# A change to a kernel

A Trainium2 kernel in raw Bass. Each change is traced through the code before it is run; then its result is given, and at the end why.

## The kernel

This version passes the check below. Parts that the changes do not touch are left out, as marked.

~~~python
from contextlib import ExitStack
import concourse.bass as bass
from concourse import mybir
ALU = mybir.AluOpType
ACT = mybir.ActivationFunctionType
F32 = mybir.dt.float32
BF16 = mybir.dt.bfloat16
F32R = mybir.dt.float32r
AX_X = mybir.AxisListType.X
P = 128
H = 16
DH = P // H
N = 256
TB = N // P
# ... lines 15 to 30 left out
BIG = 1e15
TINY = 1e-15
DEN_MIN = 1e-6
C_IDENT, C_MASK, C_ZSUM, C_LAST, C_SEL, C_WIDTH = 0, P, 2 * P, 3 * P, 4 * P, 4 * P + PAIRS * P
R_BP, R_EB, R_B2, R_WIDTH = 0, P, P + E, 2 * P + E
ROWS = 32
def after(engine, semaphore, count):
    if isinstance(count, int) and count <= 0:
        return
    engine.wait_ge(semaphore, count)
# ... lines 41 to 47 left out
    def sb(self, name, shape, dt=F32):
        return self.stack.enter_context(self.nc.sbuf_tensor(name, shape, dt))
# ... lines 50 to 53 left out
def load_and_fold(nc, io, keep, tiles):
    with ExitStack() as stack:
# ... lines 56 to 71 left out
        bank = [m.ps(f"prep{i}", [P, 512]) for i in range(4)]
# ... lines 73 to 78 left out
        def transposes(sources, dst, parts=P):
# ... lines 80 to 90 left out
        for rows, pair in ((gate_rows, keep.gateT), (up_rows, keep.upT)):
# ... lines 92 to 108 left out
        with nc.Block() as block:
# ... lines 110 to 171 left out
            def _(dve):
# ... lines 173 to 177 left out
                for n, (parts, cols, items, dst) in enumerate(jobs):
# ... lines 179 to 182 left out
                    if isinstance(dst, tuple):
# ... lines 184 to 188 left out
                        ins = nc.vector.scalar_tensor_tensor(out=lo, in0=src, scalar=scale, in1=hi, op0=ALU.mult,
                                                             op1=ALU.subtract)
                    else:
                        if len(dst.shape) == 3:
                            src = src.rearrange("p (a b) -> p a b", a=dst.shape[1])
                        if n < H // 4:
                            src, dst = src[:, :, 0:P - 1], dst[:, :, 0:P - 1]
                        ins = nc.vector.tensor_copy(dst, src)
                    ins.then_inc(bank_read[i], 1)
# ... lines 198 to 230 left out
def causal_attention(nc, keep, batches):
    pairs = batches // 2
    PT = 2 * TB
    W2 = 2 * N
    GH = 4
# ... lines 236 to 242 stand in the diff
    with ExitStack() as stack:
        m = Names(nc, stack)
        xh = m.sb("xh0", [P, PT, P])
        xTs = m.sb("xTs0", [P, W2])
# ... lines 247 to 254 left out
        pT = m.sb("pT", [P, 2, GH, 3, P])
# ... lines 256 to 263 left out
        o_ps = m.ps("o_ps0", [P, 512])
        misc = m.ps("misc0", [P, 512])
# ... lines 266 to 268 left out
        v_ready, v_done = m.sem("v_ready"), m.sem("v_done")
        g_ready, g_taken, g_rounded, g_split = m.sem("g_ready"), m.sem("g_taken"), m.sem("g_rounded"), m.sem("g_split")
        s_ready, max_done, exp_done = m.sem("s_ready"), m.sem("max_done"), m.sem("exp_done")
        p_turned, pT_done, pv_done = m.sem("p_turned"), m.sem("pT_done"), m.sem("pv_done")
        o_copied, o_turned, rec_done, attn_done = m.sem("o_copied"), m.sem("o_turned"), m.sem("rec_done"), m.sem("attn_done")
        attn_turned, attnT_done, proj_ready, res_done = m.sem("attn_turned"), m.sem("attnT_done"), m.sem("proj_ready"), m.sem("res_done")
        def heads_of(s):
            kind = s % 3
            return slice(0, GH) if kind == 0 else slice(2 * kind - 2, 2 * kind)
        def at_lag(p, s, lag):
            return (p, s - lag) if s >= lag else (p - 1, s - lag + SLOTS)
# ... lines 280 to 285 left out
        def pe_turn_x(pe, p):
            pe.wait_ge(xh_done, (p + 1) * PT)
            after(pe, res_done, p - 1)
            for t in range(PT):
                last = nc.tensor.transpose(misc[:, t * P:(t + 1) * P], xh[:, t, :], keep.ident)
            last.then_inc(xh_turned, 1)
# ... lines 292 to 303 left out
        def pe_scores(pe, p, s, i):
            k = p * SLOTS + s
            u, kind = divmod(s, 3)
            g, a = divmod(u, 2)
            gb, q = g % 2, a * TB + (kind > 0)
            if a == 0 and kind == 0:
                pe.wait_ge(g_split, p * H + (g + 1) * GH)
# ... lines 311 to 324 left out
        def pe_turn(pe, p, s):
            k = p * SLOTS + s
            pe.wait_ge(exp_done, k + 1)
            after(pe, pT_done, k - 1)
# ... lines 329 to 348 stand in the diff
            pe.wait_ge(o_copied, (p + 1) * GROUPS)
            pe.wait_ge(v_done, makes)
            after(pe, attn_done, p * PT + t)
            for g in range(GROUPS):
                last = nc.tensor.transpose(misc[:, g * P:(g + 1) * P], o[:, t // TB, g, t % TB * P:(t % TB + 1) * P],
                                           keep.ident)
            last.then_inc(o_turned, 1)
# ... lines 356 to 360 left out
        def pe_project(pe, p):
            pe.wait_ge(attnT_done, p + 1)
# ... lines 363 to 366 left out
        def act_xT(act, p):
            act.wait_ge(xh_turned, p + 1)
            after(act, v_ready, p)
            after(act, x_split, p)
# ... lines 371 to 377 stand in the diff
            act.wait_ge(g_ready, p * H + h + 1)
            after(act, g_split, p * H + h - 1)
            nc.scalar.copy(g_all[:, h % 2, :], g_ps[:, :]).then_inc(g_taken, 1)
        def act_exp(act, p, s):
            k, kind = p * SLOTS + s, s % 3
            act.wait_ge(max_done, k + 1)
            after(act, p_turned, k - 2)
            for q in range(4 if kind == 0 else 2):
                at = slice(q, q + 1) if kind == 0 else slice(2 * q, 2 * q + 2)
# ... lines 387 to 390 left out
        def act_attnT(act, p):
            act.wait_ge(attn_turned, p + 1)
            after(act, proj_ready, p)
            nc.scalar.copy(attnT[:, :], misc[:, :]).then_inc(attnT_done, 1)
# ... lines 395 to 404 left out
        def pool_add_bias(pool, p):
            pool.wait_ge(xh_done, (p + 1) * PT)
            xs = keep.x[:, bass.ds(p * PT, PT), :]
            nc.gpsimd.tensor_tensor(xs, xs, keep.biases[:, R_BP:R_BP + P].unsqueeze(1).to_broadcast([P, PT, P]),
                                    ALU.add).then_inc(bp_added, 1)
# ... lines 410 to 418 left out
        def dve_norm(dve, p):
            after(dve, xh_turned, p)
            for t in range(PT):
                n = p * PT + t
                nc.vector.tensor_scalar(xh[:, t, 0:P - 1], keep.x[:, n, 0:P - 1], keep.mv[:, n, 0:1], keep.rstd_col(n),
                                        ALU.subtract, ALU.mult).then_inc(xh_done, 1)
        def dve_max(dve, p, s):
            k, kind = p * SLOTS + s, s % 3
            dve.wait_ge(s_ready, k + 1)
            after(dve, exp_done, k - 2)
            heads = GH if kind == 0 else 2
            nc.vector.tensor_reduce(nmax[:, kind, 0:heads], s_ps[kind][:, :].rearrange("p (h n) -> p h n", h=heads),
                                    AX_X, ALU.max, negate=True).then_inc(max_done, 1)
# ... lines 432 to 444 stand in the diff
            dve.wait_ge(o_turned, p * PT + t + 1)
            by_head = misc[:, :].rearrange("p (h r) -> p h r", h=H)
            nc.vector.reciprocal(rec[:, t, :], by_head[:, :, DH]).then_inc(rec_done, 1)
            dve.wait_ge(rec_done, p * PT + t + 1)
            after(dve, attn_turned, p)
            nc.vector.tensor_tensor(attn[:, t, :].rearrange("p (h e) -> p h e", h=H), by_head[:, :, 0:DH],
                                    rec[:, t, :].unsqueeze(2).to_broadcast([P, H, DH]), ALU.mult
                                    ).then_inc(attn_done, 1)
        def dve_residual(dve, p):
            dve.wait_ge(proj_ready, p + 1)
            dve.wait_ge(bp_added, p + 1)
            xs = keep.x[:, bass.ds(p * PT, PT), :]
            nc.vector.tensor_tensor(xs, misc[:, :].rearrange("p (t d) -> p t d", t=PT), xs, ALU.add
                                    ).then_inc(res_done, 1)
        def dve_stats(dve, p):
            dve.wait_ge(res_done, p + 1)
            for t in range(PT):
                nc.vector.bn_stats(keep.stats[:, p * PT + t, :], keep.x[:, p * PT + t, :])
        def over_turns(engine, body):
            turns = pairs // 2
            def turn(r, first, last):
                for i in range(2):
                    body(2 * r + i, i, first and i == 0, last and i == 1)
# ... lines 468 to 473 left out
        END = pairs - 1
        with nc.Block() as block:
            @block.tensor
            def _(pe):
# ... lines 478 to 482 left out
                def body(p, i, first, last):
                    for s in range(SLOTS):
                        pe_scores(pe, p, s, i)
                        f = fold_in(p, s)
                        if f and not (last and s >= SLOTS - 6):
# ... lines 488 to 495 stand in the diff
                            if s == ATTN_AT:
                                pe_turn_attn(pe, p - 1)
                            if s == PROJECT_AT:
                                pe_project(pe, p - 1)
                        if not last:
                            if s == XTURN_AT:
                                pe_turn_x(pe, p + 1)
# ... lines 503 to 513 stand in the diff
                pe_project(pe, END)
            @block.scalar
            def _(act):
                act_xT(act, 0)
# ... lines 518 to 536 left out
            def _(pool):
                nc.gpsimd.memset(xh[:, :, P - 1:P], 1.0).then_inc(set_up, 1)
                nc.gpsimd.memset(ones[:, :], 1.0).then_inc(cleared, 1)
                nc.gpsimd.memset(v[:, :, :, :, DH:ROWS], 0.0).then_inc(cleared, 1)
                pool.wait_ge(cleared, 2)
                nc.gpsimd.memset(v[:, :, :, :, DH:VW], 1.0).then_inc(set_up, 2)
# ... lines 543 to 558 left out
            def _(dve):
                dve_norm(dve, 0)
                def body(p, i, first, last):
                    for s in range(SLOTS):
                        dve_max(dve, p, s)
# ... lines 564 to 570 stand in the diff
                            if BACK_AT <= s < BACK_AT + PT:
                                dve_normalise(dve, p - 1, s - BACK_AT)
                            if s == PROJECT_AT:
                                dve_residual(dve, p - 1)
# ... lines 575 to 593 left out
def route(nc, keep, wide, tiles):
    pairs = tiles // (2 * TC)
    with ExitStack() as stack:
# ... lines 597 to 617 left out
        with nc.Block() as block:
# ... lines 619 to 640 left out
                def body(p, first):
                    for i in range(2):
                        c = 2 * p + i
                        act.wait_ge(xh_turned, c + 1)
                        if not first:
                            act.wait_ge(l_ready, c - 1)
                        nc.scalar.copy(xTs[:, i, :], x_ps[i][:, :]).then_inc(xTs_done, 1)
                        act.wait_ge(xTs_done, c + 1)
                        nc.scalar.copy(wide.xT[:, c, :], xTs[:, i, :]).then_inc(xT_done, 1)
# ... lines 650 to 653 left out
            def _(dve):
# ... lines 655 to 694 left out
                def ranks(values, rank, test, width):
                    for e in range(width):
                        ins = v.memset(rank[:, :, e:e + 1], float(width - 1 - e))
# ... lines 698 to 725 left out
def experts(nc, keep, wide, tiles):
    pairs = tiles // (2 * TC)
    chunks = 2 * pairs
    with ExitStack() as stack:
# ... lines 730 to 746 left out
        down_done, res_done = m.sem("down_done"), m.sem("res_done2")
        with nc.Block() as block:
# ... lines 749 to 822 left out
            def _(dve):
# ... lines 824 to 832 left out
                def residual(c):
                    dve.wait_ge(down_done, (c + 1) * BLOCKS)
                    nc.vector.tensor_tensor(keep.x[:, bass.ds(c * TC, TC), :],
                                            y_ps[:, :].rearrange("p (t d) -> p t d", t=TC),
                                            keep.x[:, bass.ds(c * TC, TC), :], ALU.add).then_inc(res_done, 1)
# ... lines 838 to 840 left out
                def body(p, first):
                    for i in range(2):
                        c = 2 * p + i
                        for j in range(BLOCKS):
# ... lines 845 to 857 left out
                            if j == 2 and not (first and i == 0):
                                dve.wait_ge(res_done, c)
                            if j < PAIRS:
                                nc.vector.tensor_tensor(gated[:, q, :], u_ps[q][:, :], act_g[:, q, :],
                                                        ALU.mult).then_inc(gated_done, 1)
                                dve.wait_ge(gated_done, c * PAIRS + j + 1)
                                dve.wait_ge(w_ready, c * PAIRS + j + 1)
                                nc.vector.tensor_tensor(inter[:, q, :], w_ps[q][:, :], gated[:, q, :],
                                                        ALU.mult).then_inc(inter_done, 1)
                            else:
                                nc.vector.tensor_tensor(inter[:, q, :], u_ps[q][:, :], act_g[:, q, :],
                                                        ALU.mult).then_inc(inter_done, 1)
# ... lines 870 to 875 left out
                dve.wait_ge(res_done, chunks)
                statistics(chunks - 1)
def hyperbolic_attention(nc, keep, batches):
    GROUP = 4
    GROUPS = H // GROUP
    HP = H // 2
    PITCH = 64
    DROWS = 3 * DH + 4
    IROW, IROWS = 32, 6
# ... lines 885 to 900 stand in the diff
        sides = m.sb("sides", [P, 2, TB, 2, H])
        signs = m.sb("signs", [P, 2, TB, 2, H])
# ... lines 903 to 917 stand in the diff
        r_ps = [m.ps(f"r_ps{n}", [P, 512]) for n in range(2)]
        misc = m.ps("misc3", [P, 512])
        S_ = m.sem
        zeroed, v_cleared = S_("zeroed"), S_("v_cleared")
        xh_done, xh_turned, xT_done, qkv_ready = S_("xh_done3"), S_("xh_turned3"), S_("xT_done3"), S_("qkv_ready")
        hi_done, qkv_taken = S_("hi_done"), S_("qkv_taken")
# ... lines 924 to 943 stand in the diff
                last = nc.tensor.transpose(misc[:, j * P:(j + 1) * P], xh[:, j, :], keep.ident)
            last.then_inc(xh_turned, 1)
        def pe_qkv(pe, b, j):
# ... lines 947 to 952 stand in the diff
            if p == 0:
                pe.wait_ge(rows_done, b + 1)
            after(pe, rowsT_done[p % 2], b * (HP // 2) + p // 2)
            for side in range(2):
                for j in range(TB):
                    at = (side * TB + j) * P
# ... lines 959 to 965 stand in the diff
            for j in range(TB):
                for ps, r0, n in ((d_ps, 0, DROWS), (i_ps, IROW, IROWS)):
# ... lines 968 to 987 stand in the diff
            pe.wait_ge(o_copied, (b + 1) * 2)
            pe.wait_ge(hi_done, users * TB)
            pe.wait_ge(qkv_taken, users * TB)
            after(pe, attn_done, b * TB + j)
            for g in range(GROUPS):
                last = nc.tensor.transpose(misc[:, g * P:(g + 1) * P], o[:, i, g, j * P:(j + 1) * P], keep.ident)
            last.then_inc(o_turned, 1)
# ... lines 995 to 999 left out
        def pe_project(pe, b):
            pe.wait_ge(attnT_done, b + 1)
# ... lines 1002 to 1005 left out
        def act_xT(act, b):
            act.wait_ge(xh_turned, b + 1)
            after(act, qkv_ready, b * TB)
            nc.scalar.copy(xTs[:, :], misc[:, 0:N]).then_inc(xT_done, 1)
        def act_hi(act, b, j):
# ... lines 1011 to 1013 left out
            by_head = lambda n: misc[:, n * P:(n + 1) * P].rearrange("p (h e) -> p h e", h=H)
            twice = lambda n: by_head(n).unsqueeze(2).to_broadcast([P, H, 2, DH])
            first = rows[:, 0, j, :, 0:2 * DH].rearrange("p h (n e) -> p h n e", n=2)
            apart = rows[:, 1, j, :, 0:4 * DH].rearrange("p h (n e) -> p h n e", n=2)[:, :, :, 0:DH]
# ... lines 1018 to 1032 stand in the diff
            else:
                act.wait_ge(u_done, b * HP + p + 1)
                before = spare_user(b, p)
                after(act, sum_done, before[0] * HP + before[1] + 1)
                nc.scalar.activation(extra, pair, ACT.Sqrt, bias=1.0, scale=0.5)
# ... lines 1038 to 1044 stand in the diff
            act.wait_ge(ln_done, b * HP + p + 1)
            nc.scalar.activation(pair, pair, ACT.Exp, scale=-1.0 if whole else -2.0).then_inc(w_done, 1)
        def act_attnT(act, b):
            act.wait_ge(attn_turned, b + 1)
            after(act, proj_ready, b)
# ... lines 1050 to 1078 stand in the diff
                              sq[:, :, :].rearrange("p j (g e) -> p (j g) e", e=DH), AX_X, ALU.add).then_inc(norm2_done, 1)
            dve.wait_ge(norm2_done, b + 1)
            vec.tensor_scalar(gap[:, :, :, :], norm2[:, :, :, :], -1.0, 1.0, ALU.mult, ALU.add).then_inc(gap_done, 1)
            vec.tensor_scalar(rows[:, 0, :, :, NORM_Q], norm2[:, :, 0, :], 2.0, None, ALU.mult)
            vec.tensor_scalar(rows[:, 1, :, :, NORM_K], norm2[:, :, 1, :], 2.0, None, ALU.mult).then_inc(split_done, 1)
            dve.wait_ge(gap_done, b + 1)
            vec.tensor_scalar(sides[:, 0], gap[:, :, :, :], TINY, None, ALU.max)
            vec.tensor_scalar(sides[:, 1], gap[:, :, :, :], -1.0, TINY, ALU.mult, ALU.max).then_inc(sides_done, 1)
            vec.tensor_scalar(signs[:, 0], gap[:, :, :, :], 0.0, None, ALU.is_ge)
            vec.tensor_scalar(signs[:, 1], gap[:, :, :, :], 0.0, None, ALU.is_lt).then_inc(sides_done, 1)
# ... lines 1089 to 1093 left out
            vec.reciprocal(inverse[:, :, :, :, :], sides[:, :, :, :, :]).then_inc(inverse_done, 1)
        def dve_features_end(dve, b):
            vec = nc.vector
# ... lines 1097 to 1100 left out
            for a in range(2):
                ins = vec.scalar_tensor_tensor(out=far[:, a, :, :], in0=signs[:, 1 - a, :, 1, :], scalar=BIG,
                                               in1=inverse[:, a, :, 1, :], op0=ALU.mult, op1=ALU.add)
            ins.then_inc(far_done, 1)
            at = lambda side, n: rows[:, side, :, :, IROW + n:IROW + n + 4:3]
# ... lines 1106 to 1110 left out
            vec.tensor_copy(at(1, 0), there)
            vec.tensor_copy(at(1, 2), there).then_inc(inv_hi_done, 1)
            dve.wait_ge(inv_hi_done, b + 1)
            vec.tensor_tensor(at(0, 2), near, at(0, 0), ALU.subtract)
# ... lines 1115 to 1135 stand in the diff
            dve.wait_ge(o_turned, b * TB + j + 1)
            ov = misc[:, :].rearrange("p (h r) -> p h r", h=H)
            nc.vector.reciprocal(rec[:, j, :], ov[:, :, DH]).then_inc(rec_done, 1)
            dve.wait_ge(rec_done, b * TB + j + 1)
            after(dve, attn_turned, b)
            nc.vector.tensor_tensor(attn[:, j, :].rearrange("p (h e) -> p h e", h=H), ov[:, :, 0:DH],
                                    rec[:, j, :].unsqueeze(2).to_broadcast([P, H, DH]), ALU.mult
                                    ).then_inc(attn_done, 1)
        def dve_residual(dve, b):
            dve.wait_ge(proj_ready, b + 1)
            xs = keep.x[:, bass.ds(b * TB, TB), :]
            nc.vector.tensor_tensor(xs, misc[:, N:2 * N].rearrange("p (t d) -> p t d", t=TB), xs, ALU.add
                                    ).then_inc(res_done, 1)
        def dve_stats(dve, b):
            dve.wait_ge(res_done, b + 1)
# ... lines 1151 to 1310 stand in the diff
                    dve_stats(dve, b)
def mlp(nc, io, keep, y_dram, tiles):
    pairs = tiles // (2 * TC)
    chunks = 2 * pairs
    with ExitStack() as stack:
# ... lines 1316 to 1330 left out
        with nc.Block() as block:
            @block.tensor
            def _(pe):
                def turn(c, i):
                    pe.wait_ge(xh_done, (c + 1) * TC)
                    after(pe, xT_done, c)
                    for t in range(TC):
                        last = nc.tensor.transpose(x_ps[:, t * P:(t + 1) * P], xh[:, i, t, :], keep.ident)
                    last.then_inc(xh_turned, 1)
# ... lines 1340 to 1356 left out
                def body(p, first):
                    for i in range(2):
                        c = 2 * p + i
                        turn(c, i)
                        if not (first and i == 0):
                            down(c - 1, 1 - i)
                        up(c, i, first)
# ... lines 1364 to 1400 left out
                def body(p, first):
                    norm(2 * p, 0)
                    if not first:
                        finish(p - 1, 1, False)
                    norm(2 * p + 1, 1)
                    finish(p, 0, first)
# ... lines 1407 to 1413 left out
                def body(p, first):
                    for i in range(2):
                        c = 2 * p + i
                        sp.wait_ge(y_done, c + 1)
                        sp.dma_start(dram[:, bass.ds(c * TC, TC), :], y[:, i, :, :]).then_inc(stored[i], 16)
# ... lines 1419 to 1450 left out
def two_blocks(nc, io, out, batches, stop=9):
# ... lines 1452 to 1512 left out
~~~

## The check

Each version is built for the chip and then run in the instruction-level simulator with its race detector on. The run must end, and the outputs must be finite and agree with the reference within bounds. A version can fail by a data race, a semaphore race, a deadlock, NaN or inf, wrong values, a read of memory that it has not written, or a refusal by the build. The simulator fills memory that was never written with NaN and refuses most reads of bytes that still belong to an earlier tile.

## Change 1, to the kernel above

~~~diff
--- before.py
+++ after.py
@@ -236,7 +236,7 @@
     GROUPS = H // GH
     UNITS = 2 * GROUPS
     SLOTS = 3 * UNITS
-    TURN_LAG, VALUE_LAG = 2, 4
+    TURN_LAG, VALUE_LAG = 2, 6
     FOLD_AT = (0, 1, 2, 3)
     BACK_AT, ATTN_AT, PROJECT_AT = 5, 10, 12
     NORM_AT, XTURN_AT, VALUES_AT = 10, 14, 16
@@ -329,20 +329,19 @@
             for c in range(4):
                 last = nc.tensor.transpose(t_ps[s % 2][:, c * P:(c + 1) * P], prob[:, s % 3, c, :], keep.ident)
             last.then_inc(p_turned, 1)
-        def pe_values(pe, p, s, i):
-            u, kind = divmod(s, 3)
+        def pe_values(pe, p, u, i):
             g, a = divmod(u, 2)
-            pe.wait_ge(pT_done, p * SLOTS + s + 1)
-            if a == 0 and kind == 1:
+            pe.wait_ge(pT_done, p * SLOTS + 3 * u + 3)
+            if a == 0:
                 after(pe, o_copied, p * GROUPS + g)
                 if g == 0:
                     pe.wait_ge(v_done, p + 1)
-            for q in (2 * kind - 2, 2 * kind - 1):
-                out = o_ps[q * ROWS:(q + 1) * ROWS, a * N:(a + 1) * N]
-                h = g * GH + q
-                nc.tensor.matmul(out, v[:, i, a * TB, h, :], pT[:, u % 2, q, 0:2, :], start=True, stop=False,
-                                 skip_group_check=True)
-                last = nc.tensor.matmul(out[:, P:N], v[:, i, a * TB + 1, h, :], pT[:, u % 2, q, 2, :], start=False,
+            for q in range(GH):
+                nc.tensor.matmul(o_ps[q * ROWS:(q + 1) * ROWS, a * N:(a + 1) * N], v[:, i, a * TB, g * GH + q, :],
+                                 pT[:, u % 2, q, 0:2, :], start=True, stop=False, skip_group_check=True)
+            for q in range(GH):
+                last = nc.tensor.matmul(o_ps[q * ROWS:(q + 1) * ROWS, a * N + P:(a + 1) * N],
+                                        v[:, i, a * TB + 1, g * GH + q, :], pT[:, u % 2, q, 2, :], start=False,
                                         stop=True, skip_group_check=True)
             last.then_inc(pv_done, 1)
         def pe_turn_back(pe, p, t, makes):
@@ -371,7 +370,7 @@
             nc.scalar.copy(xTs[:, :], misc[:, :]).then_inc(xTs_done, 1)
         def act_values(act, p, i):
             act.wait_ge(v_ready, p + 1)
-            after(act, pv_done, (p - 1) * 2 * UNITS)
+            after(act, pv_done, (p - 1) * UNITS)
             nc.scalar.copy(v[:, i, :, :, 0:DH], misc[:, :].rearrange("p (t h e) -> p t h e", t=PT, h=H)
                            ).then_inc(v_done, 1)
         def act_fold(act, p, h):
@@ -432,13 +431,13 @@
         def dve_turned(dve, p, s):
             u, kind = divmod(s, 3)
             dve.wait_ge(p_turned, p * SLOTS + s + 1)
-            after(dve, pv_done, (p * UNITS + u - 1) * 2)
+            after(dve, pv_done, p * UNITS + u - 1)
             dst = pT[:, u % 2, :, 0, :] if kind == 0 else pT[:, u % 2, heads_of(s), 1:3, :]
             src = t_ps[s % 2][:, :]
             src = src.rearrange("p (h n) -> p h n", h=GH) if kind == 0 else src.rearrange("p (h c n) -> p h c n", h=2, c=2)
             nc.vector.tensor_copy(dst, src).then_inc(pT_done, 1)
         def dve_copy_o(dve, p, g):
-            dve.wait_ge(pv_done, (p * GROUPS + g + 1) * 4)
+            dve.wait_ge(pv_done, (p * GROUPS + g + 1) * 2)
             after(dve, o_turned, p * PT)
             nc.vector.tensor_copy(o[:, :, g, :], o_ps[:, :].rearrange("p (a n) -> p a n", a=2)).then_inc(o_copied, 1)
         def dve_normalise(dve, p, t):
@@ -488,8 +487,9 @@
                             pe_fold(pe, *f, i if s < SLOTS - 6 else 1 - i)
                         if s >= TURN_LAG or not first:
                             pe_turn(pe, *at_lag(p, s, TURN_LAG))
-                        if (s - VALUE_LAG) % 3 and (s >= VALUE_LAG or not first):
-                            pe_values(pe, *at_lag(p, s, VALUE_LAG), i if s >= VALUE_LAG else 1 - i)
+                        if s % 3 == 0 and (s >= VALUE_LAG or not first):
+                            done = at_lag(p, s, VALUE_LAG)
+                            pe_values(pe, done[0], done[1] // 3, i if s >= VALUE_LAG else 1 - i)
                         if not first:
                             if BACK_AT <= s < BACK_AT + PT:
                                 pe_turn_back(pe, p - 1, s - BACK_AT, p + 1)
@@ -503,11 +503,10 @@
                             if s == VALUES_AT:
                                 pe_make_values(pe, p + 1)
                 over_turns(pe, body)
-                for s in range(SLOTS - VALUE_LAG, SLOTS):
-                    if s >= SLOTS - TURN_LAG:
-                        pe_turn(pe, END, s)
-                    if s % 3:
-                        pe_values(pe, END, s, 1)
+                for s in range(SLOTS - TURN_LAG, SLOTS):
+                    pe_turn(pe, END, s)
+                for u in range(UNITS - 2, UNITS):
+                    pe_values(pe, END, u, 1)
                 for t in range(PT):
                     pe_turn_back(pe, END, t, pairs)
                 pe_turn_attn(pe, END)
@@ -564,7 +563,7 @@
                         if s >= TURN_LAG or not first:
                             dve_turned(dve, *at_lag(p, s, TURN_LAG))
                         lagged = s - VALUE_LAG
-                        if lagged % 6 == 5 and (lagged >= 0 or not first):
+                        if lagged % 6 == 3 and (lagged >= 0 or not first):
                             done = at_lag(p, s, VALUE_LAG)
                             dve_copy_o(dve, done[0], done[1] // 6)
                         if not first:
@@ -885,16 +884,17 @@
     NORM_Q, NORM_K = 3 * DH, 3 * DH + 2
     W2 = 2 * N
     SPARE = 6
-    PRODUCTS = (0, 1, 4, 6)
+    RING = 12
+    TURN = 3
+    PRODUCTS = (0, 1, 2, 6)
     ROWS_BY_VECTOR = (3, 5)
-    TURN_ROWS_AT = 4
+    EARLY_ROWS = 6
     VALUES_AT = (2, 3, 5, 6)
     BACK_AT, ATTN_AT, PROJECT_AT = 4, 6, 7
     with ExitStack() as stack:
         m = Names(nc, stack)
         xh = m.sb("xh3", [P, TB, P])
         xTs = m.sb("xTs3", [P, N])
-        vst = m.sb("vst", [P, TB, P])
         sq = m.sb("sq", [P, TB, 2 * P])
         norm2 = m.sb("norm2", [P, TB, 2, H])
         gap = m.sb("gap", [P, TB, 2, H])
@@ -903,15 +903,14 @@
         inverse = m.sb("inverse", [P, 2, TB, 2, H])
         far = m.sb("far", [P, 2, TB, H])
         rows = m.sb("rows", [P, 2, TB, H, PITCH], F32R)
-        rowsT = m.sb("rowsT", [P, HP, 2, N], F32R)
-        u = m.sb("u", [P, 2, HP, 2 * W2])
+        rowsT = m.sb("rowsT", [P, RING, 2, N], F32R)
+        u = m.sb("u", [P, RING, 2 * W2])
         spare = m.sb("spare", [P, SPARE, 2 * W2])
-        v = m.sb("v3", [P, 2, TB, H, ROWS])
-        o = m.sb("o3", [P, 2, GROUPS, N])
+        v = m.sb("v3", [P, TURN, TB, H, ROWS])
+        o = m.sb("o3", [P, TURN, GROUPS, N])
         rec = m.sb("rec3", [P, TB, H])
         attn = m.sb("attn3", [P, TB, P])
         attnT = m.sb("attnT3", [P, N])
-        one = m.sb("one3", [P, 1])
         d_ps = m.ps("d_ps", [P, 2 * W2])
         i_ps = m.ps("i_ps", [P, 2 * W2])
         o_ps = m.ps("o_ps3", [P, 512])
@@ -924,20 +923,21 @@
         norm2_done, split_done, gap_done = S_("norm2_done"), S_("split_done"), S_("gap_done")
         sides_done, inverse_done, masked_done, far_done = S_("sides_done"), S_("inverse_done"), S_("masked_done"), S_("far_done")
         inv_hi_done, rows_done, rows_turned, rowsT_done = S_("inv_hi_done"), S_("rows_done"), S_("rows_turned"), [S_(f"rowsT_done{n}") for n in range(2)]
-        v_done = S_("v_done3")
         pair_ready, dist_done, u_done = S_("pair_ready"), S_("dist_done"), S_("u_done")
         prod_done, root_done, sum_done, ln_done, w_done, pv_done = S_("prod_done"), S_("root_done"), S_("sum_done3"), S_("ln_done"), S_("w_done"), S_("pv_done3")
         o_copied, o_turned, rec_done, attn_done = S_("o_copied3"), S_("o_turned3"), S_("rec_done3"), S_("attn_done3")
         attn_turned, attnT_done, proj_ready, res_done = S_("attn_turned3"), S_("attnT_done3"), S_("proj_ready3"), S_("res_done3")
         def spare_user(b, p):
             return (b, p - SPARE) if p >= SPARE else (b - 1, p + SPARE if p + SPARE < HP else p)
+        def slot(i, p):
+            return (i * HP + p) % RING
         def next_pair(b, p, one_after):
             if p + 1 < HP:
                 return b, p + 1
             return (b + 1, 0) if one_after else None
         def pe_turn_x(pe, b):
             pe.wait_ge(xh_done, (b + 1) * TB)
-            after(pe, res_done, b - 3)
+            after(pe, attnT_done, b - 3)
             after(pe, hi_done, b * TB)
             after(pe, qkv_taken, b * TB)
             for j in range(TB):
@@ -947,6 +947,7 @@
             pe.wait_ge(xT_done, b + 1)
             after(pe, hi_done, b * TB + j)
             after(pe, qkv_taken, b * TB + j)
+            after(pe, res_done, b - 3)
             nc.tensor.matmul(misc[:, 0:3 * P], xTs[:, j * P:(j + 1) * P], keep.qkvoT[:, 0:3, :], start=True,
                              stop=True).then_inc(qkv_ready, 1)
         def pe_turn_rows(pe, b, p):
@@ -959,7 +960,7 @@
                     src = rows[:, side, j, 2 * p:2 * p + 2, :].rearrange("p h f -> p (h f)").bitcast(F32)
                     last = nc.tensor.transpose(r_ps[p % 2][:, at:at + P], src, keep.ident)
             last.then_inc(rows_turned, 1)
-        def pe_pairs(pe, b, p):
+        def pe_pairs(pe, b, p, i):
             pe.wait_ge(rowsT_done[p % 2], b * (HP // 2) + p // 2 + 1)
             after(pe, dist_done, b * HP + p)
             after(pe, u_done, b * HP + p)
@@ -968,20 +969,22 @@
                     for e in range(2):
                         at = slice(e * PITCH + r0, e * PITCH + r0 + n)
                         last = nc.tensor.matmul(ps[:, e * W2 + j * N:e * W2 + (j + 1) * N],
-                                                rowsT[at, p, 1, j * P:(j + 1) * P], rowsT[at, p, 0, :],
+                                                rowsT[at, slot(i, p), 1, j * P:(j + 1) * P],
+                                                rowsT[at, slot(i, p), 0, :],
                                                 start=True, stop=True)
             last.then_inc(pair_ready, 1)
         def pe_values(pe, b, g, i):
             pe.wait_ge(w_done, b * HP + 2 * g + 2)
             if g == 0:
-                pe.wait_ge(v_done, b + 1)
+                pe.wait_ge(qkv_taken, (b + 1) * TB)
             if g % 2 == 0:
                 after(pe, o_copied, b * 2 + g // 2)
             for j in range(TB):
                 for q in range(GROUP):
                     out = o_ps[q * ROWS:(q + 1) * ROWS, (g % 2) * N:(g % 2 + 1) * N]
                     at = q % 2 * W2 + j * N
-                    last = nc.tensor.matmul(out, v[:, i, j, g * GROUP + q, :], u[:, i, 2 * g + q // 2, at:at + N],
+                    last = nc.tensor.matmul(out, v[:, i, j, g * GROUP + q, :],
+                                            u[:, slot(i, 2 * g + q // 2), at:at + N],
                                             start=(j == 0), stop=(j == TB - 1), skip_group_check=True)
             last.then_inc(pv_done, 1)
         def pe_turn_o(pe, b, j, i, users):
@@ -1018,15 +1021,15 @@
             nc.scalar.activation(first, twice(0), ACT.Copy, scale=-4.0)
             nc.scalar.activation(apart, twice(1), ACT.Copy)
             nc.scalar.activation(sq[:, j, :], misc[:, 0:2 * P], ACT.Square).then_inc(hi_done, 1)
-        def copy_rows(engine, b, p):
+        def copy_rows(engine, b, p, i):
             engine.wait_ge(rows_turned, b * HP + p + 1)
-            after(engine, pair_ready, (b - 1) * HP + p + 1)
-            dst = rowsT[:, p, :, :].rearrange("p s n -> p (s n)")
+            after(engine, pair_ready, b * HP + p - RING + 1)
+            dst = rowsT[:, slot(i, p), :, :].rearrange("p s n -> p (s n)")
             src = r_ps[p % 2][:, :]
             ins = nc.scalar.copy(dst, src) if engine is nc.scalar else nc.vector.tensor_copy(dst, src)
             ins.then_inc(rowsT_done[p % 2], 1)
         def act_roots(act, b, p, i):
-            pair, extra = u[:, i, p, :], spare[:, p % SPARE, :]
+            pair, extra = u[:, slot(i, p), :], spare[:, p % SPARE, :]
             if p in PRODUCTS:
                 act.wait_ge(prod_done, b * len(PRODUCTS) + PRODUCTS.index(p) + 1)
                 last = nc.scalar.activation(extra, extra, ACT.Sqrt)
@@ -1038,7 +1041,7 @@
                 last = nc.scalar.activation(pair, pair, ACT.Sqrt, scale=0.5)
             last.then_inc(root_done, 1)
         def act_weights(act, b, p, i):
-            pair = u[:, i, p, :]
+            pair = u[:, slot(i, p), :]
             whole = p in PRODUCTS
             act.wait_ge(sum_done, b * HP + p + 1)
             nc.scalar.activation(pair, pair, ACT.Ln, bias=1.0 if whole else 0.0).then_inc(ln_done, 1)
@@ -1050,29 +1053,22 @@
             nc.scalar.copy(attnT[:, :], misc[:, 0:N]).then_inc(attnT_done, 1)
         def pool_sum(pool, b, p, i):
             pool.wait_ge(root_done, b * HP + p + 1)
-            nc.gpsimd.tensor_tensor(u[:, i, p, :], u[:, i, p, :], spare[:, p % SPARE, :], ALU.add).then_inc(sum_done, 1)
-        def pool_values(pool, b, i):
-            pool.wait_ge(qkv_taken, (b + 1) * TB)
-            after(pool, pv_done, (b - 1) * GROUPS)
-            for j in range(TB):
-                ins = nc.gpsimd.tensor_tensor(v[:, i, j, :, 0:DH], vst[:, j, :].rearrange("p (h e) -> p h e", h=H),
-                                              one[:, :].unsqueeze(2).to_broadcast([P, H, DH]), ALU.mult)
-            ins.then_inc(v_done, 1)
+            nc.gpsimd.tensor_tensor(u[:, slot(i, p), :], u[:, slot(i, p), :], spare[:, p % SPARE, :], ALU.add).then_inc(sum_done, 1)
         def dve_norm(dve, b):
             after(dve, xh_turned, b)
             for j in range(TB):
                 t = b * TB + j
                 nc.vector.tensor_scalar(xh[:, j, :], keep.x[:, t, :], keep.mv[:, t, 0:1], keep.rstd_col(t),
                                         ALU.subtract, ALU.mult).then_inc(xh_done, 1)
-        def dve_lo(dve, b, j):
+        def dve_lo(dve, b, j, i):
             vec = nc.vector
             dve.wait_ge(hi_done, b * TB + j + 1)
-            after(dve, v_done, b)
+            after(dve, pv_done, (b - TURN + 1) * GROUPS)
             by_head = lambda n: misc[:, n * P:(n + 1) * P].rearrange("p (h e) -> p h e", h=H)
             vec.scalar_tensor_tensor(out=rows[:, 0, j, :, 2 * DH:3 * DH], in0=by_head(0), scalar=-4.0,
                                      in1=rows[:, 0, j, :, 0:DH], op0=ALU.mult, op1=ALU.subtract)
             vec.tensor_tensor(rows[:, 1, j, :, DH:2 * DH], by_head(1), rows[:, 1, j, :, 0:DH], ALU.subtract)
-            vec.tensor_copy(vst[:, j, :], misc[:, 2 * P:3 * P]).then_inc(qkv_taken, 1)
+            vec.tensor_copy(v[:, i, j, :, 0:DH], by_head(2)).then_inc(qkv_taken, 1)
         def dve_features(dve, b):
             vec = nc.vector
             vec.tensor_reduce(norm2[:, :, :, :].rearrange("p j s h -> p (j s h)"),
@@ -1115,21 +1111,21 @@
             vec.tensor_tensor(at(1, 1), there, at(1, 0), ALU.subtract).then_inc(rows_done, 1)
         def dve_distances(dve, b, p, i):
             dve.wait_ge(pair_ready, b * HP + p + 1)
-            after(dve, pv_done, (b - 2) * GROUPS + p // 2 + 1)
-            nc.vector.tensor_scalar(u[:, i, p, :], d_ps[:, :], 0.0, None, ALU.max).then_inc(dist_done, 1)
+            after(dve, pv_done, b * GROUPS + p // 2 - RING // 2 + 1)
+            nc.vector.tensor_scalar(u[:, slot(i, p), :], d_ps[:, :], 0.0, None, ALU.max).then_inc(dist_done, 1)
         def dve_ratio(dve, b, p, i):
             dve.wait_ge(dist_done, b * HP + p + 1)
-            nc.vector.scalar_tensor_tensor(out=u[:, i, p, :], in0=i_ps[:, :], scalar=1.0 / DEN_MIN,
-                                           in1=u[:, i, p, :], op0=ALU.min, op1=ALU.mult).then_inc(u_done, 1)
+            nc.vector.scalar_tensor_tensor(out=u[:, slot(i, p), :], in0=i_ps[:, :], scalar=1.0 / DEN_MIN,
+                                           in1=u[:, slot(i, p), :], op0=ALU.min, op1=ALU.mult).then_inc(u_done, 1)
         def dve_product(dve, b, p, i):
             dve.wait_ge(u_done, b * HP + p + 1)
             before = spare_user(b, p)
             after(dve, sum_done, before[0] * HP + before[1] + 1)
-            nc.vector.scalar_tensor_tensor(out=spare[:, p % SPARE, :], in0=u[:, i, p, :], scalar=2.0,
-                                           in1=u[:, i, p, :], op0=ALU.add, op1=ALU.mult).then_inc(prod_done, 1)
+            nc.vector.scalar_tensor_tensor(out=spare[:, p % SPARE, :], in0=u[:, slot(i, p), :], scalar=2.0,
+                                           in1=u[:, slot(i, p), :], op0=ALU.add, op1=ALU.mult).then_inc(prod_done, 1)
         def dve_copy_o(dve, b, n, i):
             dve.wait_ge(pv_done, b * GROUPS + 2 * n + 2)
-            after(dve, o_turned, (b - 1) * TB)
+            after(dve, o_turned, (b - TURN + 1) * TB)
             nc.vector.tensor_copy(o[:, i, 2 * n:2 * n + 2, :], o_ps[:, :].rearrange("p (g n) -> p g n", g=2)
                                   ).then_inc(o_copied, 1)
         def dve_normalise(dve, b, j):
@@ -1151,160 +1147,162 @@
             for j in range(TB):
                 nc.vector.bn_stats(keep.stats[:, b * TB + j, :], keep.x[:, b * TB + j, :])
         def over_batches(engine, body):
-            turns = batches // 2
-            def turn(r, first, last):
-                for i in range(2):
-                    b = 2 * r + i
-                    body(b, i, not (first and i == 0), not first, not (last and i == 1), not last)
-            turn(0, True, turns == 1)
-            if turns > 2:
-                turn(1, False, False)
-            if turns > 3:
-                with engine.Fori(2, turns - 1) as r:
-                    turn(r, False, False)
-            if turns > 1:
-                turn(turns - 1, False, True)
+            def turn(r, some):
+                for i in range(some):
+                    b = TURN * r + i
+                    known = isinstance(b, int)
+                    body(b, i, not known or b >= 1, not known or b >= 2, not known or b >= 3, not known or b + 1 < batches,
+                         not known or b + 2 < batches)
+            whole = batches // TURN
+            turn(0, TURN)
+            with engine.Fori(1, whole) as r:
+                turn(r, TURN)
+            turn(whole, batches % TURN)
         END = batches - 1
         with nc.Block() as block:
             @block.tensor
             def _(pe):
-                pe.wait_ge(zeroed, 5)
+                pe.wait_ge(zeroed, 4)
                 pe_turn_x(pe, 0)
                 for j in range(TB):
                     pe_qkv(pe, 0, j)
-                for p in range(HP):
+                for p in range(EARLY_ROWS):
                     pe_turn_rows(pe, 0, p)
-                pe_pairs(pe, 0, 0)
-                def body(b, i, one_before, two_before, one_after, two_after):
+                pe_turn_x(pe, 1)
+                pe_pairs(pe, 0, 0, 0)
+                def body(b, i, one_before, two_before, three_before, one_after, two_after):
                     for p in range(HP):
-                        if one_after and p == 0:
-                            pe_turn_x(pe, b + 1)
                         following = next_pair(b, p, one_after)
                         if following:
-                            pe_pairs(pe, *following)
+                            pe_pairs(pe, *following, i if p + 1 < HP else (i + 1) % TURN)
+                        if one_after and p in (0, 2):
+                            pe_qkv(pe, b + 1, p // 2)
+                        if p == 0:
+                            for r in range(EARLY_ROWS, HP):
+                                pe_turn_rows(pe, b, r)
                         if one_before and p in VALUES_AT:
-                            pe_values(pe, b - 1, VALUES_AT.index(p), 1 - i)
-                        if one_after:
-                            if p in (1, 2):
-                                pe_qkv(pe, b + 1, p - 1)
-                            if p >= TURN_ROWS_AT:
-                                for r in (2 * (p - TURN_ROWS_AT), 2 * (p - TURN_ROWS_AT) + 1):
-                                    pe_turn_rows(pe, b + 1, r)
+                            pe_values(pe, b - 1, VALUES_AT.index(p), (i - 1) % TURN)
                         if two_before:
                             if BACK_AT <= p < BACK_AT + TB:
-                                pe_turn_o(pe, b - 2, p - BACK_AT, i, b + 2 if one_after else batches)
+                                pe_turn_o(pe, b - 2, p - BACK_AT, (i - 2) % TURN, b + 2 if one_after else batches)
                             if p == ATTN_AT:
                                 pe_turn_attn(pe, b - 2)
                             if p == PROJECT_AT:
                                 pe_project(pe, b - 2)
+                        if one_after:
+                            for r in {5: (0, 1), 6: (2, 3), 7: (4, 5)}.get(p, ()):
+                                pe_turn_rows(pe, b + 1, r)
+                        if two_after and p == HP - 1:
+                            pe_turn_x(pe, b + 2)
                 over_batches(pe, body)
                 def finish(b):
                     after(pe, res_done, b)
                     for j in range(TB):
-                        pe_turn_o(pe, b, j, b % 2, batches)
+                        pe_turn_o(pe, b, j, b % TURN, batches)
                     pe_turn_attn(pe, b)
                     pe_project(pe, b)
                 finish(END - 1)
                 for g in range(GROUPS):
-                    pe_values(pe, END, g, 1)
+                    pe_values(pe, END, g, END % TURN)
                 finish(END)
             @block.scalar
             def _(act):
-                act.wait_ge(zeroed, 5)
+                act.wait_ge(zeroed, 4)
                 act_xT(act, 0)
                 for j in range(TB):
                     act_hi(act, 0, j)
-                for p in range(HP):
+                for p in range(EARLY_ROWS):
                     if p not in ROWS_BY_VECTOR:
-                        copy_rows(act, 0, p)
-                def body(b, i, one_before, two_before, one_after, two_after):
+                        copy_rows(act, 0, p, 0)
+                def body(b, i, one_before, two_before, three_before, one_after, two_after):
                     if one_before:
                         nc.scalar.preload_act_table_set("natural_log_exp_and_others")
+                    if one_after:
+                        act_xT(act, b + 1)
+                    if one_before:
+                        copy_rows(act, b, 4, i)
                     for p in range(HP):
                         if one_before:
-                            act_weights(act, b - 1, p, 1 - i)
-                        if one_after:
-                            if p == 0:
-                                act_xT(act, b + 1)
-                            if p in (2, 3):
-                                act_hi(act, b + 1, p - 2)
-                            if p == HP - 1:
-                                copy_rows(act, b + 1, 0)
+                            act_weights(act, b - 1, p, (i - 1) % TURN)
+                        if p < HP - EARLY_ROWS:
+                            copy_rows(act, b, EARLY_ROWS + p, i)
+                        if one_after and p in (1, 3):
+                            act_hi(act, b + 1, p // 2)
                     for p in range(HP):
                         act_roots(act, b, p, i)
+                        if two_before and p == 5:
+                            act_attnT(act, b - 2)
                         if one_after:
-                            for r in {0: (1,), 1: (2,), 3: (4,), 5: (6,), 6: (7,)}.get(p, ()):
-                                copy_rows(act, b + 1, r)
-                        if two_before and p == 4:
-                            act_attnT(act, b - 2)
+                            for r in {2: (0,), 3: (1,), 4: (2,)}.get(p, ()):
+                                copy_rows(act, b + 1, r, (i + 1) % TURN)
                 over_batches(act, body)
                 nc.scalar.preload_act_table_set("natural_log_exp_and_others")
                 act_attnT(act, END - 1)
                 for p in range(HP):
-                    act_weights(act, END, p, 1)
+                    act_weights(act, END, p, END % TURN)
                 act_attnT(act, END)
             @block.gpsimd
             def _(pool):
                 nc.gpsimd.memset(rows[:, :, :, :, :].bitcast(F32), 0.0).then_inc(v_cleared, 1)
                 nc.gpsimd.memset(v[:, :, :, :, DH:ROWS], 0.0).then_inc(v_cleared, 1)
-                nc.gpsimd.memset(one[:, :], 1.0).then_inc(zeroed, 1)
                 pool.wait_ge(v_cleared, 2)
                 nc.gpsimd.memset(rows[:, 0, :, :, NORM_K:NORM_K + 2].bitcast(F32), 1.0).then_inc(zeroed, 1)
                 nc.gpsimd.memset(rows[:, 1, :, :, NORM_Q:NORM_Q + 2].bitcast(F32), 1.0).then_inc(zeroed, 1)
                 nc.gpsimd.memset(v[:, :, :, :, DH:VW], 1.0).then_inc(zeroed, 2)
-                pool.wait_ge(zeroed, 5)
-                def body(b, i, one_before, two_before, one_after, two_after):
-                    pool_values(pool, b, i)
+                def body(b, i, one_before, two_before, three_before, one_after, two_after):
                     for p in range(HP):
                         pool_sum(pool, b, p, i)
                 over_batches(pool, body)
             @block.vector
             def _(dve):
                 dve_norm(dve, 0)
-                dve.wait_ge(zeroed, 5)
+                dve.wait_ge(zeroed, 4)
                 for j in range(TB):
-                    dve_lo(dve, 0, j)
+                    dve_lo(dve, 0, j, 0)
                 dve_features(dve, 0)
                 dve_features_end(dve, 0)
                 dve_norm(dve, 1)
                 for p in ROWS_BY_VECTOR:
-                    copy_rows(dve, 0, p)
+                    copy_rows(dve, 0, p, 0)
                 dve_distances(dve, 0, 0, 0)
-                def body(b, i, one_before, two_before, one_after, two_after):
+                def body(b, i, one_before, two_before, three_before, one_after, two_after):
                     for p in range(HP):
                         dve_ratio(dve, b, p, i)
+                        if p == 0 and one_before:
+                            copy_rows(dve, b, 5, i)
+                        if p == 0 and three_before:
+                            dve_residual(dve, b - 3)
+                            dve_stats(dve, b - 3)
+                        if p == 7 and one_after:
+                            copy_rows(dve, b + 1, 3, (i + 1) % TURN)
                         if p in PRODUCTS:
                             dve_product(dve, b, p, i)
+                        if two_before and BACK_AT + 1 <= p < BACK_AT + 1 + TB:
+                            dve_normalise(dve, b - 2, p - BACK_AT - 1)
                         if one_after:
-                            if p in (2, 3):
-                                dve_lo(dve, b + 1, p - 2)
+                            if p in (1, 3):
+                                dve_lo(dve, b + 1, p // 2, (i + 1) % TURN)
                             if p == 3:
                                 dve_features(dve, b + 1)
+                            if p == 4:
                                 dve_features_end(dve, b + 1)
-                            for r in ROWS_BY_VECTOR:
-                                if p == TURN_ROWS_AT + r // 2:
-                                    copy_rows(dve, b + 1, r)
                         if one_before:
                             if p == VALUES_AT[1] + 1:
-                                dve_copy_o(dve, b - 1, 0, 1 - i)
+                                dve_copy_o(dve, b - 1, 0, (i - 1) % TURN)
                             if p == VALUES_AT[3] + 1:
-                                dve_copy_o(dve, b - 1, 1, 1 - i)
-                        if two_before:
-                            if BACK_AT <= p < BACK_AT + TB:
-                                dve_normalise(dve, b - 2, p - BACK_AT)
-                            if p == PROJECT_AT:
-                                dve_residual(dve, b - 2)
-                                dve_stats(dve, b - 2)
-                        if two_after and p == 5:
+                                dve_copy_o(dve, b - 1, 1, (i - 1) % TURN)
+                        if two_after and p == 6:
                             dve_norm(dve, b + 2)
                         following = next_pair(b, p, one_after)
                         if following:
-                            dve_distances(dve, *following, i if p + 1 < HP else 1 - i)
+                            dve_distances(dve, *following, i if p + 1 < HP else (i + 1) % TURN)
                 over_batches(dve, body)
+                dve_residual(dve, END - 2)
+                dve_stats(dve, END - 2)
                 for b in (END - 1, END):
                     if b == END:
                         for n in range(2):
-                            dve_copy_o(dve, b, n, 1)
+                            dve_copy_o(dve, b, n, b % TURN)
                     for j in range(TB):
                         dve_normalise(dve, b, j)
                     dve_residual(dve, b)
~~~

### Trace

1. Hunks in order.
 - `VALUE_LAG` goes 4 to 6.
 - Causal `pe_values` works per unit u (o_ps, pT, v, `pv_done`), and the `pv_done` counts halve in `act_values`, `dve_turned` and `dve_copy_o`. Calls, tail and copy slot follow.
 - Hyperbolic gets `RING = 12`, `TURN = 3` and new `PRODUCTS`. `vst`, `one` and `v_done` go. rowsT and u become rings of 12 slots; v and o get 3 buffers.
 - `pe_turn_x` waits on `attnT_done` where it waited on `res_done`; `pe_qkv` gains the `res_done` wait.
 - `dve_lo` writes v directly, and `pool_values` goes.
 - `over_batches` runs in threes. All four bodies are reordered, and the residual moves to `b - 3`.

2. Causal, with SLOTS = 24 and UNITS = 8. At s = 6 PE runs u = 0, at s = 9 u = 1, at s = 0 of the next pair u = 6, and at s = 3 u = 7. Unit u needs `pT_done` 3u+3, i.e. slots up to 3u+2. PE has turned slot s-2 = 3u+4 by then, so the wait can be met. `dve_turned` for unit u overwrites `pT[:, u % 2]`, last read by u-2, and waits `p * UNITS + u - 1`, which covers exactly u-2. That unit is issued at s = 3u, before the first turn of u is copied at s = 3u+2.

3. `dve_copy_o`: `lagged % 6 == 3` gives s = 9, 15, 21 and 3. At s = 9 slot 3 gives g = 0 and needs `pv_done` 2, the units 0 and 1. At s = 3, `at_lag` gives slot 21, so g = 3. These slots equal the old ones (lag 4, residue 5), so the unprinted DVE tail sees the same remaining work. The PE tail turns slots 22 and 23, then runs units 6 and 7.

4. Do four `start=True` matmuls ahead of four accumulates clear each other's bits? Each q writes its own 32 partitions. By the Trainium skill's PSUM page the clear covers one bank times the quadrants written, so the quadrants are independent. The a = 1 start clears bits of finished a = 0 columns but not their data.

5. Hyperbolic rings, HP = 8. `slot(i, p)` is (8b+p) mod 12, of period three batches, matching i = b mod 3. rowsT: pair 8b+p waits `pair_ready` 8b+p-11, so pair 8b+p-12 was read. u: `dve_distances` waits 4b + p//2 - 5, the group holding pair 8b+p-12. Both are exact. For v, `dve_lo` waits (b-2)*4, so batch b-3 is finished; for o, `o_turned` (b-2)*2 likewise.

6. The removed v path: PE now waits `qkv_taken` (b+1)*2, incremented by the v copy itself. Columns from DH up come from Pool, under `zeroed`: 1+1+2 = 4, as waited. The copy is [P, 16, 8] fp32 from misc to SBUF on the Vector engine, a legal operand pair.

7. Space per partition: rowsT +8 KiB, u -16 KiB, v +4 KiB, o +4 KiB, vst -1 KiB. The total shrinks.

8. `over_batches`: in the loop `two_after` is taken as true, so its last batch 3*whole-1 must have b+2 inside. This holds for batches % 3 == 2 (8, 32, 128). The batch count is on left-out lines, so no finding rests on it.

9. Deadlock walk of body b.
 - PE p0: pairs 1, qkv(b+1,0), rows 6 and 7. Row 6 needs row 4, copied by ACT right after `act_xT`; row 7 needs row 5, copied by DVE at p0 after the first ratio.
 - qkv(b+1,0) needs `res_done` b-2, the residual of b-3 at DVE p0, whose projection PE issued in body b-1.
 - DVE `distances(b,4)` at p3 needs values(b-1,0), at PE p2. `distances(b+1,0)` needs group 2, at PE p5, which needs `dve_copy_o` at p4.
 - Row 5 of b+1 at PE p7 needs row 3, copied by DVE at p7 after ratio 7.
 
 No cycle appears. The tail's `finish(END-1)` needs `res_done` END-1, supplied by `dve_residual(dve, END - 2)` first.

10. Is `rows` overwritten early by `act_hi(b+1,0)`, now that rows 6 and 7 of b are turned late? ACT copies row 7 of b immediately before it, waiting `rows_turned` 8b+8. Closed. `rowsT_done[1]` mixes ACT and DVE, but PE turns row 3 only after row 1's copy, so the increments are ordered.

11. misc, one bank of 512 fp32. Body 2, PE p7: `pe_project(pe, 0)`, rows 4 and 5 of batch 3, then `pe_turn_x(pe, 4)`. That turn waits `xh_done` 10, `attnT_done` 1, `hi_done` 8 and `qkv_taken` 8. None of these says that `dve_residual(dve, 0)` has read `misc[:, N:2 * N]`. The turn writes `misc[:, 0:256]` and the residual reads columns 256 to 511: disjoint bytes, same bank, all 128 partitions.

12. Does another chain order them? DVE reaches the residual of batch 0 in body 3 at p0, after `copy_rows(dve, 3, 5, 0)`, which waits for row 5, issued on PE just before turn_x(4). So nothing places the residual before the turn, and the residual waits only on `proj_ready` 1, so nothing places it after. The two become ready at about the same moment. The new `res_done` wait sits in `pe_qkv`, after turn_x. Before the change turn_x(4) ran in body 3 with `res_done` 1, which closed exactly this.

13. `act_xT(act, 4)` then reads `misc[:, 0:N]` on `xh_turned` 5, again unordered with the residual's read of the same bank. The Trainium skill's PSUM page says any two different engines on one bank and quadrant collide, disjoint columns and read against read included, and that guarding must go by bank, not address.

14. Weighing. The byte-level dependencies, counts, space and engine order close. What remains is the misc bank: turn_x(b+2) on PE against residual(b-2) on DVE, first at b = 2 and every batch after, close in time by construction. The check names unordered accesses and its race detector would be expected to report this pair; a detector going by bytes alone would let it through, which is the main doubt. The forecast is a data race in the form of a PSUM bank conflict.

Verdict before the run: it fails with a data race (chance of passing: 40 in 100).

### Result

The version failed with a data race.

~~~text
PsumBankConflict: PSUM bank conflict (core 0): DVE READ(misc3) and the earlier PE WRITE(misc3) both use PSUM bank 7, partitions 0-31, and nothing orders them: the earlier instruction is PE instruction #7639 and engine DVE is only synchronized with PE instructions through #7637.
Prior Instruction I-10105 :  PE Matmult out=[dt.float32@misc3_set+128:[[512, 128], [1, 128]]] in=[dt.float32@ident_set:[[128, 128], [1, 128]], dt.float32@xh3_set+128:[[256, 128], [1, 128]]] start_tensor_calc=True stop_tensor_calc=True is_transpose=True tile_size=(128, 128) tile_position=(0, 0)  update:S[xh_turned3]++1
Current Instruction I-12789 : DVE TensorTensor out=[dt.float32@x_set:R[DVE_tmp_12798][[8192, 128], [1, 256]]] in=[dt.float32@misc3_set+256:[[512, 128], [1, 256]], dt.float32@x_set:R[DVE_tmp_12798][[8192, 128], [1, 256]]] op=AluOpType.add  update:S[res_done3]++1
~~~

## Trying a fix

Steps 11 and 12 found this. The PE WRITE at misc3+128 is `pe_turn_x`'s second transpose; the DVE READ at misc3+256 incrementing `res_done3` is `dve_residual`. `pe_turn_x` must wait `res_done` b-3 again; that also covers the `act_xT` read in step 13.

~~~diff
--- before.py
+++ after.py
@@ -938,5 +938,5 @@
         def pe_turn_x(pe, b):
             pe.wait_ge(xh_done, (b + 1) * TB)
-            after(pe, attnT_done, b - 3)
+            after(pe, res_done, b - 3)
             after(pe, hi_done, b * TB)
             after(pe, qkv_taken, b * TB)
~~~

`pe_turn_x(4)` now waits `res_done` 1, the residual of batch 0. The new risk is deadlock: DVE reaches that residual after ratio 0 and row 5 of batch 3, whose PE work precedes the turn, while `dve_norm(4)` needs only turn 3. That closes without a cycle, and buffers are unchanged. The remaining doubt is a second fault beyond this stop, on left-out lines or in the rings. Chance of passing: 87 in 100.

The patched version passed the check.

The run confirms that the one changed line suffices in the simulator; it was not run on a chip. The patch cures the fault and keeps the turn at `p == HP - 1`. It gives up the overlap of that turn, and of the PE work queued behind it, with row 5's copy and the residual. The wait on `res_done` in `pe_qkv` is now implied through `xT_done` and could go.

## Why change 1 failed

The rule is order by PSUM bank and 32-partition quadrant, not by address. Before the change `after(pe, res_done, b - 3)` in `pe_turn_x` gave it. `attnT_done` cannot stand in for it: ACT raises it before the projection exists, so it says nothing of the residual.

A chip would be harmed when the two overlap: by the Trainium skill's PSUM page they raise `PSUM_COLLISION`, and colliding reads mostly return wrong data.

The trace in hindsight. The forecast was right. Steps 11 and 12 decided it: they name the two accesses, the disjoint columns of one bank, and row 5 as the last PE work that DVE is known to have seen.

Step 14 is false in "first at b = 2 and every batch after": the turn stands under `if two_after and p == HP - 1:`, so the last two batches have none. Step 1 overstates in "All four bodies are reordered": Pool's body loses its `pool_values` call, and its sums keep their order.

The result settles step 14's doubt about a detector going by bytes: this one goes by bank. Step 13's second conflict, `act_xT` against the residual, was not reported; the patched version lacks it, since the turn that `act_xT` waits for now follows `res_done`. Step 8 left the batch count open, as it is not printed.

To carry over. When a wait on a shared PSUM bank is exchanged for an earlier semaphore or moved to a later instruction, list every other engine's last access to the same bank and quadrants, reads and disjoint columns included, and check that the next access is still ordered after each, directly or through a chain of waits.
